# A change to a kernel

A Trainium2 kernel in raw Bass. Each change is traced through the code before it is run; then its result is given, and at the end why.

## The inputs

From the reference program:

~~~python
kernel_name = 'mk_xattn_ffn_d2_seqx_r4_48d137'
~~~

The reference program's inputs, by name, type and shape:

~~~text
x: float32 [32, 112, 256]
ctx_768: float32 [32, 375, 192]
L0_xattn_w_q: float32 [256, 256]
L0_xattn_b_q: float32 [256]
L0_xattn_w_k: float32 [192, 256]
L0_xattn_b_k: float32 [256]
L0_xattn_w_v: float32 [192, 256]
L0_xattn_b_v: float32 [256]
L0_xattn_w_o: float32 [256, 256]
L0_xattn_b_o: float32 [256]
L0_ffn_ln1_w: float32 [256]
L0_ffn_ln1_b: float32 [256]
L0_ffn_ln2_w: float32 [256]
L0_ffn_ln2_b: float32 [256]
L0_ffn_Wqkv: float32 [256, 768]
L0_ffn_bqkv: float32 [768]
L0_ffn_Wo: float32 [256, 256]
L0_ffn_bo: float32 [256]
L0_ffn_gate_W: float32 [256, 8]
L0_ffn_fc1_w: float32 [8, 1024, 256]
L0_ffn_fc1_b: float32 [8, 1024]
L0_ffn_fc2_w: float32 [8, 256, 1024]
L0_ffn_fc2_b: float32 [8, 256]
L1_xattn_Wq: float32 [256, 512]
L1_xattn_Wk: float32 [192, 512]
L1_xattn_Wv: float32 [192, 512]
L1_xattn_Wo: float32 [512, 256]
L1_xattn_bo: float32 [256]
L1_ffn_weight: float32 [256, 256]
L1_ffn_bias: float32 [256]
~~~

## The kernel

This version passes the check below. Parts that the changes do not touch are left out, as marked.

~~~python
from contextlib import ExitStack
import concourse.bass as bass
from concourse import mybir
F32 = mybir.dt.float32
BF16 = mybir.dt.bfloat16
U32 = mybir.dt.uint32
ALU = mybir.AluOpType
ACT = mybir.ActivationFunctionType
AX = mybir.AxisListType.X
NB = 32
T = 112
D = 256
CTX = 375
KC = 125
CK = 96
# ... lines 16 to 22 left out
MX = 32
MX_MAX = 7.5
def wait(eng, sem, value):
    if isinstance(value, int) and value <= 0:
        return
    eng.wait_ge(sem, value)
def exists(b, n=NB):
    return not isinstance(b, int) or 0 <= b < n
def over_batches(eng, step, before=1, after=1):
    for b in range(-before, 2):
        step(b, b % 2)
    with eng.Fori(1, NB // 2 - 1) as i:
        step(2 * i, 0)
        step(2 * i + 1, 1)
    for b in range(NB - 2, NB + after):
        step(b, b % 2)
# ... lines 39 to 47 left out
class Core:
    TURN, VALUE = 2, 3
    def __init__(self, nc, ctx, name, psum, units, heads, keys, chunk, vdim, place, mask=None, ident_bf=None):
        self.units, self.heads, self.keys, self.chunk = units, heads, keys, chunk
# ... lines 52 to 63 left out
        sem = lambda n: ctx.enter_context(nc.semaphore(f"{name}_{n}"))
# ... lines 65 to 75 left out
        self.values_ready = sem("values_ready")
    def wait_spread(self, eng, b, u):
        if self.wide:
            wait(eng, self.spread_dve, b * self.units + u + 1)
            wait(eng, self.spread_act, b * self.units + u + 1)
        else:
            wait(eng, self.spread_act if u % 2 else self.spread_dve, b * (self.units // 2) + u // 2 + 1)
# ... lines 83 to 104 left out
    def pe_values(self, pe, b, u, v):
        self.wait_spread(pe, b, u)
        for c in range(self.chunks):
            for j in range(self.heads):
                row, block = self.place(u, j)
# ... lines 110 to 113 left out
        last.then_inc(self.values_ready, 1)
# ... lines 115 to 132 left out
    def spread_of(self, u, half):
        to = self.probsT[u % 2][:, :, :, :].rearrange("p h c t -> p h (c t)")
        of = self.turned[u % len(self.turned)]
        return (to[:, half, :], of[:, half, :]) if self.wide else (to, of)
    def dve_spread(self, dve, b, u):
        n = b * self.units + u
        if self.wide or u % 2 == 0:
            dve.wait_ge(self.turned_ready, n + 1)
            wait(dve, self.values_ready, n - 1)
            dve.tensor_copy(*self.spread_of(u, 0)).then_inc(self.spread_dve, 1)
    def act_spread(self, act, b, u):
        n = b * self.units + u
        if self.wide or u % 2 == 1:
            act.wait_ge(self.turned_ready, n + 1)
            wait(act, self.values_ready, n - 1)
            act.activation(*self.spread_of(u, 1), ACT.Copy).then_inc(self.spread_act, 1)
# ... lines 149 to 156 left out
    def behind(self, b, u, lag):
        return (b, u - lag) if u >= lag else (b - 1, u - lag + self.units)
class Norm:
    def __init__(self, nc, ctx, name, consts):
        sb = lambda n, shape: ctx.enter_context(nc.sbuf_tensor(f"{name}_{n}", shape, F32))
        sem = lambda n: ctx.enter_context(nc.semaphore(f"{name}_{n}"))
# ... lines 163 to 166 left out
        self.rows_ready = sem("rows_ready")
# ... lines 168 to 180 left out
    def dve_apply(self, dve, n, out, rows):
        dve.wait_ge(self.rstd_ready, n + 1)
        dve.wait_ge(self.moments_ready, 3 * n + 3)
        dve.tensor_scalar(out, rows, self.moments[:, 0:1], self.rstd[:, 0:1], ALU.subtract, ALU.mult)\
           .then_inc(self.rows_ready, 1)
def row(ap, b):
    return ap[0:T, bass.ds(b, 1), :].rearrange("p a d -> p (a d)")
def cross_first(nc, mem, ctx_t, w, residual):
    H, HD = 16, 16
    U = H // 2
    with ExitStack() as ctx:
        sb = lambda n, shape, dt=F32: ctx.enter_context(nc.sbuf_tensor(f"a_{n}", shape, dt))
        sem = lambda n: ctx.enter_context(nc.semaphore(f"a_{n}"))
        ident, psum = mem["ident"], mem["psum"]
        proj = psum["proj"]
        head = lambda u, j: (u // 4, 2 * (u % 2) + j, (u // 2) % 2)
        core = Core(nc, ctx, "a", psum, U, 2, CTX, KC, 32,
                    lambda u, j: (32 * head(u, j)[1], 2 * head(u, j)[0] + head(u, j)[2]))
        norm = Norm(nc, ctx, "a_norm", mem)
        wq, wk, wv = sb("wq", [128, 2, D]), sb("wk", [CK, 2, D]), sb("wv", [CK, 2, D])
# ... lines 201 to 203 left out
        cT = [sb(f"cT{i}", [CK, 2, CTX]) for i in range(2)]
        xn = sb("xn", [T, D])
        xT = sb("xT", [128, 2, T])
        qT = [sb(f"qT{i}", [128, 2, 2, T]) for i in range(2)]
        kT = [sb(f"kT{i}", [128, 2, CTX]) for i in range(2)]
# ... lines 209 to 214 left out
        wo_in, x_in, c_in, slots_cleared = sem("wo_in"), [sem("x_in0"), sem("x_in1")], [sem("c_in0"), sem("c_in1")], mem["slots_cleared"]
        xT_mm, xT_ready = sem("xT_mm"), sem("xT_ready")
        q_mm, q_ready = sem("q_mm"), sem("q_ready")
        k_mm, k_ready = sem("k_mm"), sem("k_ready")
        v_mm, v_ready = sem("v_mm"), sem("v_ready")
        o_ready, op_mm, o_biased, x_ready = sem("o_ready"), sem("op_mm"), sem("o_biased"), sem("x_ready")
        with nc.Block() as block:
            @block.sync
            def _(sp):
                sp.dma_start(mem["ident"][:, :], w["ident"]).then_inc(weights_in, 16)
                sp.dma_start(residual[0:T, 0:2, :], w["x"].rearrange("b t d -> t b d")[:, 0:2, :]).then_inc(x_in[0], 16)
# ... lines 226 to 231 left out
                sp.dma_start(wk[:, :, :], w["L0_xattn_w_k"].rearrange("(k p) n -> p k n", p=CK)).then_inc(weights_in, 16)
                sp.dma_start(wv[:, :, :], w["L0_xattn_w_v"].rearrange("(k p) n -> p k n", p=CK)).then_inc(weights_in, 16)
                for b in range(2):
                    sp.dma_start(cT[b][:, :, :], ctx_t[b].rearrange("(k p) s -> p k s", p=CK)).then_inc(c_in[b], 16)
                sp.dma_start(residual[0:T, 2:NB, :], w["x"].rearrange("b t d -> t b d")[:, 2:NB, :]).then_inc(x_in[1], 16)
                sp.wait_ge(cleared, 3)
                for blk in range(4):
                    for r in range(4):
                        at = (8 * (blk // 2) + 2 * r + blk % 2) * HD
                        sp.dma_start(wo[32 * r:32 * r + HD, blk, :], w["L0_xattn_w_o"][at:at + HD, :]).then_inc(wo_in, 16)
# ... lines 242 to 245 left out
                def load(b, par):
                    sp.wait_ge(v_mm, 3 * (b - 1))
                    sp.dma_start(cT[par][:, :, :], ctx_t[bass.ds(b, 1)].rearrange("a (k p) s -> p (a k) s", p=CK))\
                      .then_inc(c_in[par], 16)
# ... lines 250 to 266 left out
            def _(act):
                act.wait_ge(bias_in, 80)
                def step(b, par):
                    nxt = b + 1
                    for u in range(U):
                        if u == 4 and exists(nxt):
                            act.wait_ge(xT_mm, nxt + 1)
                            wait(act, q_mm, nxt)
                            act.activation(xT[:, :, :].rearrange("p k t -> p (k t)"), proj[:, 0:2 * T], ACT.Copy)\
                               .then_inc(xT_ready, 1)
                        if exists(b):
                            core.act_exp(act, b, u)
                        if u in (3, 5) and exists(nxt):
                            t = (u - 3) // 2
                            act.wait_ge(k_mm, 2 * nxt + t + 1)
                            act.activation(kT[1 - par][:, t, :], proj[:, 0:CTX], ACT.Identity, bias=bk[:, t:t + 1])\
                               .then_inc(k_ready, 1)
# ... lines 284 to 286 left out
                        if u == 2 and exists(b - 1):
                            act.wait_ge(core.values_ready, b * U)
# ... lines 289 to 293 left out
            def _(dve):
# ... lines 295 to 300 left out
                def step(b, par):
# ... lines 302 to 304 left out
                    for u in range(U):
# ... lines 306 to 310 left out
                        if u < 3 and exists(b):
                            dve.wait_ge(v_mm, 3 * b + u + 1)
                            wait(dve, core.values_ready, (b - 1) * U)
                            dve.tensor_tensor(v[par][:, u, :, 0:HD], proj[0:KC, 0:D].rearrange("p (h d) -> p h d", h=H),
                                              bv[0:KC, :].rearrange("p (h d) -> p h d", h=H), ALU.add).then_inc(v_ready, 1)
                        if u == 2 and exists(nxt):
                            norm.dve_moments(dve, nxt, row(residual, nxt))
                        if u == 3 and exists(nxt):
                            wait(dve, xT_mm, nxt)
# ... lines 320 to 323 left out
                        if u == 6 and exists(nxt):
                            dve.wait_ge(q_mm, nxt + 1)
# ... lines 326 to 329 left out
                            last.then_inc(q_ready, 1)
                        if u == 4 and exists(b - 1):
                            dve.wait_ge(op_mm, b)
                            dve.tensor_tensor(o[:, :], proj[0:T, 0:D], bo[0:T, :], ALU.add).then_inc(o_biased, 1)
                            dve.wait_ge(o_biased, b)
                            x = row(residual, b - 1)
                            dve.tensor_tensor(x, x, o[:, :], ALU.add).then_inc(x_ready, 1)
                over_batches(dve, step)
            @block.tensor
            def _(pe):
                pe.wait_ge(weights_in, 64)
                def step(b, par):
# ... lines 342 to 348 left out
                    def v_of(buffer):
                        def of(u, j, c):
# ... lines 351 to 353 left out
                    def k_product(t):
                        for k in range(2):
                            last = pe.matmul(proj[:, 0:CTX], wk[:, k, t * 128:(t + 1) * 128], cT[1 - par][:, k, :],
                                             start=(k == 0), stop=(k == 1))
                        last.then_inc(k_mm, 1)
                    for u in range(U):
                        if exists(b):
                            if u == 0:
                                pe.wait_ge(q_ready, b + 1)
                                pe.wait_ge(k_ready, 2 * b + 2)
                            core.pe_scores(pe, b, u, q_of, k_of)
                        if u < 3 and exists(b):
                            wait(pe, v_ready, 3 * b + u)
# ... lines 367 to 369 left out
                            last.then_inc(v_mm, 1)
                        if u == 3 and exists(nxt):
                            pe.wait_ge(c_in[1 - par], 8 * (nxt + par + 1))
                            wait(pe, v_ready, 3 * b + 3)
                            k_product(0)
                        if u == 4 and exists(nxt):
                            pe.wait_ge(norm.rows_ready, nxt + 1)
                            pe.wait_ge(k_ready, 2 * nxt + 1)
                            for k in range(2):
                                last = pe.transpose(proj[:, k * T:(k + 1) * T], xn[:, k * 128:(k + 1) * 128], ident[0:T, 0:T])
                            last.then_inc(xT_mm, 1)
                        if u == 6 and exists(nxt):
                            pe.wait_ge(k_ready, 2 * nxt + 2)
# ... lines 383 to 386 left out
                            last.then_inc(q_mm, 1)
# ... lines 388 to 391 left out
                        if exists(at[0]):
                            if u == 3:
                                pe.wait_ge(v_ready, 3 * b + 3)
                                wait(pe, o_ready, b)
                            core.pe_values(pe, *at, v_of(par if u >= 3 else 1 - par))
                        if u == 4 and exists(b - 1):
                            pe.wait_ge(wo_in, 16 * 16)
                            pe.wait_ge(o_ready, b)
                            if exists(nxt):
                                pe.wait_ge(xT_ready, nxt + 1)
# ... lines 402 to 404 left out
                        if u == 5 and exists(nxt):
                            pe.wait_ge(xT_ready, nxt + 1)
# ... lines 407 to 409 left out
def self_attention(nc, mem, w, residual, rows, logits):
    H, HD = 16, 16
    U = H // 4
    with ExitStack() as ctx:
        sb = lambda n, shape, dt=F32: ctx.enter_context(nc.sbuf_tensor(f"s_{n}", shape, dt))
        sem = lambda n: ctx.enter_context(nc.semaphore(f"s_{n}"))
        ident, psum = mem["ident"], mem["psum"]
# ... lines 417 to 419 left out
        core = Core(nc, ctx, "s", psum, U, 4, T, T, 32, lambda u, j: (32 * j, u), causal, ident_bf)
# ... lines 421 to 432 left out
        qT = [sb(f"qT{i}", [128, 2, 2, T]) for i in range(2)]
        kT = [sb(f"kT{i}", [128, 2, T]) for i in range(2)]
# ... lines 435 to 442 left out
        q_mm, q_ready = sem("q_mm"), sem("q_ready")
        k_mm, k_ready = sem("k_mm"), sem("k_ready")
        v_mm, v_ready = sem("v_mm"), sem("v_ready")
        bqm_ready = sem("bqm_ready")
        o_ready, op_mm, o_biased, o_added = sem("o_ready"), sem("op_mm"), sem("o_biased"), sem("o_added")
        x_ready, n2_kept = sem("x_ready"), sem("n2_kept")
# ... lines 449 to 461 left out
        with nc.Block() as block:
            @block.sync
            def _(sp):
# ... lines 465 to 467 left out
                for blk in range(4):
                    for r in range(4):
                        at = (8 * (r // 2) + 2 * blk + r % 2) * HD
                        sp.dma_start(wo[32 * r:32 * r + HD, blk, :], w["L0_ffn_Wo"][at:at + HD, :]).then_inc(wo_in, 16)
            @block.gpsimd
            def _(pool):
                pool.memset(wo[:, :, :], 0.0).then_inc(cleared, 1)
                def step(b, par):
# ... lines 476 to 479 left out
                    if exists(b - 1):
                        pool.wait_ge(o_added, b)
                        x = row(residual, b - 1)
                        pool.tensor_tensor(x, x, row(rows, b - 1), ALU.add).then_inc(x_ready, 1)
                        norm_o.pool_rstd(pool, b - 1)
                    if exists(b - 2):
                        pool.wait_ge(norm_o.rows_ready, b - 1)
                        pool.tensor_tensor(held[:, :], mem["minus_half"][0:1, :], mem["minus_half"][0:1, :], ALU.add)
                        pool.tensor_copy(row(rows, b - 2), n2[:, :]).then_inc(n2_kept, 1)
                over_batches(pool, step, 2, 2)
            @block.scalar
            def _(act):
                act.wait_ge(weights_in, 16 * len(loads))
                act.wait_ge(bqm_ready, 1)
                def step(b, par):
                    nxt = b + 1
                    for u in range(U):
                        if u == 0 and exists(nxt):
                            act.wait_ge(nT_mm, nxt + 1)
                            wait(act, v_mm, nxt)
                            for k in range(2):
                                last = act.activation(nT[:, k, :], pa[:, k * T:(k + 1) * T], ACT.Identity,
                                                      scale=ln1w[:, k:k + 1], bias=ln1b[:, k:k + 1])
# ... lines 503 to 508 stand in the diff
                                for e in range(2):
                                    last = act.activation(qT[1 - par][:, t, e, :], pb[:, t * T:(t + 1) * T], ACT.Identity,
                                                          scale=mem["qmask"][:, e:e + 1], bias=bqm[:, t, e:e + 1])
                            last.then_inc(q_ready, 1)
                        if u == 2 and exists(nxt):
                            act.wait_ge(k_mm, nxt + 1)
                            for t in range(2):
# ... lines 516 to 524 stand in the diff
                            for k in range(2):
                                last = act.activation(n2T[:, k, :], pc[:, k * T:(k + 1) * T], ACT.Identity,
                                                      scale=ln2w[:, k:k + 1], bias=ln2b[:, k:k + 1])
                            last.then_inc(n2T_ready, 1)
                        if u == 2 and exists(b - 1):
                            act.wait_ge(core.values_ready, b * U)
                            wait(act, op_mm, b - 1)
                            act.activation(oT[:, :, :].rearrange("p k t -> p (k t)"), psum["out"][:, 0:4 * T], ACT.Copy)\
                               .then_inc(o_ready, 1)
                over_batches(act, step, 2, 2)
            @block.vector
            def _(dve):
# ... lines 537 to 543 left out
                        last = dve.tensor_tensor(bqm[:, t, e:e + 1], bqk[:, t:t + 1], mem["qmask"][:, e:e + 1], ALU.mult)
                last.then_inc(bqm_ready, 1)
                def step(b, par):
                    nxt, ahead = b + 1, b + 2
                    for u in range(U):
                        if exists(b):
                            core.dve_max(dve, b, u)
# ... lines 551 to 556 stand in the diff
                            norm_o.dve_apply(dve, b - 2, n2[:, :], row(rows, b - 2))
                        if exists(ahead):
                            if u == 1:
                                norm_u.dve_moments(dve, ahead, row(residual, ahead))
                            if u == 2:
                                norm_u.dve_apply(dve, ahead, row(rows, ahead), row(residual, ahead))
                                dve.wait_ge(norm_u.rows_ready, ahead + 1)
                                norm_n.dve_moments(dve, ahead, row(rows, ahead))
                            if u == 3:
                                wait(dve, nT_mm, ahead - 1)
                                norm_n.dve_apply(dve, ahead, nn[par][:, :], row(rows, ahead))
                        if u == 3 and exists(nxt):
                            dve.wait_ge(v_mm, nxt + 1)
                            wait(dve, core.values_ready, (nxt - 1) * U)
                            dve.tensor_tensor(v[1 - par][:, :, 0:HD], pb[0:T, 0:D].rearrange("p (h d) -> p h d", h=H),
                                              bv[0:T, :].rearrange("p (h d) -> p h d", h=H), ALU.add).then_inc(v_ready, 1)
# ... lines 573 to 581 stand in the diff
                            wait(dve, o_added, b - 1)
                            dve.tensor_tensor(o[:, :], pa[0:T, 0:D], bo[0:T, :], ALU.add).then_inc(o_biased, 1)
                            dve.wait_ge(o_biased, b)
                            dve.tensor_tensor(y, y, o[:, :], ALU.add).then_inc(o_added, 1)
                            dve.wait_ge(o_added, b)
                            norm_o.dve_moments(dve, b - 1, y)
                over_batches(dve, step, 2, 2)
            @block.tensor
            def _(pe):
                pe.wait_ge(weights_in, 16 * len(loads))
                def step(b, par):
                    nxt = b + 1
                    def q_of(u, j):
                        t, r, e = head(u, j)
                        return qT[par][32 * r:32 * r + 32, t, e, :]
                    def k_of(u, j):
                        t, r, _ = head(u, j)
                        return kT[par][32 * r:32 * r + 32, t, :]
                    def v_of(buffer):
                        def of(u, j, c):
                            t, r, e = head(u, j)
                            return v[buffer][:, 8 * t + 2 * r + e, :]
                        return of
# ... lines 605 to 611 left out
                    for u in range(U):
                        if exists(b):
                            if u == 0:
                                pe.wait_ge(q_ready, b + 1)
                                pe.wait_ge(k_ready, b + 1)
                            core.pe_scores(pe, b, u, q_of, k_of)
                        if u == 0 and exists(nxt):
                            pe.wait_ge(norm_n.rows_ready, nxt + 1)
                            wait(pe, o_biased, b - 1)
                            for k in range(2):
                                last = pe.transpose(pa[:, k * T:(k + 1) * T], nn[1 - par][:, k * 128:(k + 1) * 128], ident[0:T, 0:T])
                            last.then_inc(nT_mm, 1)
                        if u == 1 and exists(nxt):
                            pe.wait_ge(nT_ready, nxt + 1)
                            wait(pe, v_ready, b + 1)
                            qk_product(pb, 0, q_mm)
                        if u == 2 and exists(nxt):
                            qk_product(pa, 2, k_mm)
                        if u == 3 and exists(nxt):
                            pe.wait_ge(q_ready, nxt + 1)
                            for k in range(2):
                                last = pe.matmul(pb[0:T, 0:D], nT[:, k, :], wqkv[:, k, 2 * D:3 * D], start=(k == 0), stop=(k == 1))
                            last.then_inc(v_mm, 1)
# ... lines 635 to 642 left out
                        if u == 1 and exists(b - 2):
                            pe.wait_ge(norm_o.rows_ready, b - 1)
# ... lines 645 to 649 left out
                        if exists(at[0]):
                            if u == 3:
                                pe.wait_ge(v_ready, b + 1)
                                wait(pe, o_ready, b)
                            core.pe_values(pe, *at, v_of(par if u >= 3 else 1 - par))
                        if u == 3 and exists(b - 1):
                            pe.wait_ge(wo_in, 16 * 16)
                            pe.wait_ge(o_ready, b)
                            if exists(nxt):
                                pe.wait_ge(k_ready, nxt + 1)
# ... lines 660 to 663 left out
def quantise_steps(dve, link, out, x, ap, blocks, parts):
# ... lines 665 to 668 left out
    scale, inv, t, magic, q, d = ap["scale"], ap["inv"], ap["t"], ap["magic"], ap["q"], ap["d"]
# ... lines 670 to 685 left out
MX_LINKS = 12
def route(nc, mem, w, rows, logits):
    with ExitStack() as ctx:
        sb = lambda n, shape, dt=F32: ctx.enter_context(nc.sbuf_tensor(f"r_{n}", shape, dt))
        sem = lambda n: ctx.enter_context(nc.semaphore(f"r_{n}"))
        psum, ident = mem["psum"], mem["ident"]
# ... lines 692 to 699 left out
        before, ones = sb("before", [T, T]), sb("ones", [T, 128])
# ... lines 701 to 707 left out
              "scale": sb("scale", [128, D // MX]), "inv": sb("inv", [128, D // MX])}
# ... lines 709 to 712 left out
        turned = psum["scores"][0]
        with nc.Block() as block:
            @block.sync
            def _(sp):
                for dst, src in ((before[:, :], w["before"]), (expert_no[:, :], w["expert_no"]), (tile_no[:, :], w["tile_no"]),
                                 (wf[:, :].rearrange("p (k d) -> p k d", k=2), w["L1_ffn_weight"].rearrange("(k p) d -> p k d", p=128))):
# ... lines 719 to 737 left out
            def _(dve):
# ... lines 739 to 795 left out
                dve.tensor_copy(mem["wf_t"][:, :, :], turned[:, :, 0:D]).then_inc(w_out, 1)
# ... lines 797 to 805 left out
def experts(nc, mem, w, rows):
    with ExitStack() as ctx:
        sem = lambda n: ctx.enter_context(nc.semaphore(f"e_{n}"))
        psum, ident = mem["psum"], mem["ident"]
# ... lines 810 to 812 left out
        xT = [rows[:, 10 + i, :].rearrange("p (k t) -> p k t", k=2) for i in range(2)]
# ... lines 814 to 820 left out
        xT_mm, xT_ready = sem("xT_mm"), sem("xT_ready")
# ... lines 822 to 827 left out
        with nc.Block() as block:
            @block.sync
            def _(sp):
# ... lines 831 to 833 left out
                def step(t, par):
                    nxt = t + 1
                    if exists(nxt, MOE_TILES):
                        wait(sp, xT_mm, nxt - 1)
# ... lines 838 to 858 left out
            def _(dve):
                dve.wait_ge(bias_in, 32)
                def step(t, par):
# ... lines 862 to 866 left out
                    if exists(nxt, MOE_TILES):
                        dve.wait_ge(xT_mm, nxt + 1)
                        wait(dve, pre_mm, nxt - 1)
                        for k in range(2):
                            last = dve.tensor_scalar(xT[1 - par][:, k, :], x_ps[:, k * TILE:(k + 1) * TILE],
                                                     mem["ln2w"][:, k:k + 1], mem["ln2b"][:, k:k + 1], ALU.mult, ALU.add)
                        last.then_inc(xT_ready, 1)
                    if exists(t - 1, MOE_TILES):
# ... lines 875 to 878 left out
                        dve.tensor_tensor(y[1 - par], y_ps[:, 0:D], b2[:, bass.ds(e, 1), :].rearrange("p a d -> p (a d)"), ALU.add)\
# ... lines 880 to 882 left out
            def _(pe):
# ... lines 884 to 886 left out
                def step(t, par):
                    nxt = t + 1
                    if exists(t, MOE_TILES):
                        e = pe.value_load(mem["tile_expert"][0:1, bass.ds(t, 1)], min_val=0, max_val=NE - 1)
                        pe.wait_ge(xT_ready, t + 1)
                        wait(pe, pre_ready, t)
                        for half in range(2):
                            for k in range(2):
                                last = pe.matmul(pre_mm_out[:, half, :], xT[par][:, k, :],
# ... lines 896 to 898 left out
                    if exists(nxt, MOE_TILES):
                        pe.wait_ge(x_in[1 - par], 8 * (nxt + par + 1))
                        wait(pe, xT_ready, nxt)
                        for k in range(2):
                            last = pe.transpose(x_ps[:, k * TILE:(k + 1) * TILE], xg[1 - par][:, k * 128:(k + 1) * 128], ident[:, :])
                        last.then_inc(xT_mm, 1)
# ... lines 905 to 913 left out
                    if exists(t, MOE_TILES):
                        pe.wait_ge(pre_ready, t + 1)
                        wait(pe, h_ready, t)
                        for c in range(NCH):
                            last = pe.transpose(hidden_T[:, c // 4, (c % 4) * TILE:(c % 4 + 1) * TILE], pre[:, c * 128:(c + 1) * 128], ident[:, :])
                        last.then_inc(hT_mm, 1)
                over_tiles(pe, step)
def cross_last(nc, mem, ctx_t, w, residual, out):
    H, HD = 8, 64
    U = H // 2
    INNER = H * HD
    with ExitStack() as ctx:
        sb = lambda n, shape, dt=F32: ctx.enter_context(nc.sbuf_tensor(f"c_{n}", shape, dt))
# ... lines 927 to 932 stand in the diff
        wo = sb("wo", [128, 4, D])
        bo, bf = sb("bo", [128, D]), sb("bf", [128, D])
        cT = [sb(f"cT{i}", [CK, 2, CTX]) for i in range(2)]
        got = [[sb(f"got{i}{s}", [T, D]) for s in range(TOP)] for i in range(2)]
        held = sb("held", [1, 2])
        index = [[sb(f"index{i}{s}", [T, 1], U32) for s in range(TOP)] for i in range(2)]
        xn, xq, xd = sb("xn", [T, D]), sb("xq", [T, D]), sb("xd", [T, D])
        xT, xdT = sb("xT", [128, 2, T]), sb("xdT", [128, 2, T])
        qT = [sb(f"qT{i}", [128, 4, T]) for i in range(2)]
        kT = [sb(f"kT{i}", [128, 4, CTX]) for i in range(2)]
        v = [sb(f"v{i}", [KC, 3, INNER]) for i in range(2)]
        oT = sb("oT", [128, 4, T])
        o, f, fo = sb("o", [T, D]), sb("f", [T, D]), [sb("fo0", [T, D]), sb("fo1", [T, D])]
        mx = {n: sb(f"mx_{n}", [T, D // MX if n in ("scale", "inv") else D]) for n in ("scale", "inv", "t", "magic", "q", "d")}
        weights_in, c_in = sem("weights_in"), [sem("c_in0"), sem("c_in1")]
        got_in = [[sem(f"got_in{i}{s}") for s in range(TOP)] for i in range(2)]
        indexed, mixed_first, mixed = sem("indexed"), sem("mixed_first"), sem("mixed")
        xT_mm, xT_ready = sem("xT_mm"), sem("xT_ready")
        q_mm, q_ready = sem("q_mm"), sem("q_ready")
        k_mm, k_ready = sem("k_mm"), sem("k_ready")
        v_mm, v_ready = sem("v_mm"), sem("v_ready")
# ... lines 954 to 959 stand in the diff
            (wv[:, :, :], w["L1_xattn_Wv"].rearrange("(k p) n -> p k n", p=CK)),
            (wo[:, :, :], w["L1_xattn_Wo"].rearrange("(k p) n -> p k n", p=128)),
            (bo[:, :], w["L1_xattn_bo"].partition_broadcast(128)),
            (bf[:, :], w["L1_ffn_bias"].partition_broadcast(128)),
        ]
        with nc.Block() as block:
            @block.sync
            def _(sp):
                for b in range(2):
                    sp.dma_start(cT[b][:, :, :], ctx_t[b].rearrange("(k p) s -> p k s", p=CK)).then_inc(c_in[b], 16)
                for dst, src in loads:
                    sp.dma_start(dst, src).then_inc(weights_in, 16)
                def step(b, par):
                    if exists(b) and exists(b + 2):
                        sp.wait_ge(v_mm, 3 * (b + 1))
                        sp.dma_start(cT[par][:, :, :], ctx_t[bass.ds(b + 2, 1)].rearrange("a (k p) s -> p (a k) s", p=CK))\
                          .then_inc(c_in[par], 16)
                    if exists(b - 2):
                        sp.wait_ge(f_ready, b - 1)
                        sp.dma_start(out[bass.ds(b - 2, 1)].rearrange("a t d -> (a t) d"), fo[par][:, :]).then_inc(f_out[par], 16)
                over_batches(sp, step, 1, 2)
                for i in range(2):
                    sp.wait_ge(f_out[i], 16 * NB // 2)
            @block.gpsimd
            def _(pool):
                def fetch(b, par):
# ... lines 986 to 990 left out
                    pool.tensor_tensor(held[:, par:par + 1], mem["minus_half"][0:1, :], mem["minus_half"][0:1, :], ALU.add)
                    for s in range(TOP):
                        pool.indirect_dma_start(got[par][s][:, :], None, mem["expert_rows"],
                                                bass.IndirectOffsetOnAxis(ap=index[par][s][:, :], axis=0))\
                            .then_inc(got_in[par][s], 16)
                fetch(0, 0)
                def step(b, par):
                    if exists(b + 2):
# ... lines 999 to 1039 stand in the diff
                dve.wait_ge(weights_in, 16 * len(loads))
                def step(b, par):
                    nxt = b + 1
                    linked = [MX_LINKS * (b - 2)]
                    def link(instruction):
                        linked[0] = linked[0] + 1
                        instruction.then_inc(mx_step, 1)
                        dve.wait_ge(mx_step, linked[0])
                    rounding = quantise_steps(dve, link, xd, xq, mx, D // MX, T) if exists(b - 2) else []
                    for u in range(U):
                        if exists(b):
                            core.dve_max(dve, b, u)
# ... lines 1052 to 1061 stand in the diff
                                dve.wait_ge(got_in[1 - par][s], 8 * (nxt + par + 1))
                                if s > 0:
                                    dve.wait_ge(mixed_first, nxt + 1)
                                dve.scalar_tensor_tensor(x, got[1 - par][s][:, :], mem["gates"][s][:, bass.ds(nxt, 1)], x,
                                                         ALU.mult, ALU.add).then_inc(mixed_first if s == 0 else mixed, 1)
                            dve.wait_ge(mixed, nxt + 1)
                            norm.dve_moments(dve, nxt, x)
# ... lines 1069 to 1098 stand in the diff
                            dve.wait_ge(x_ready, b)
                            norm_f.dve_moments(dve, b - 1, x)
                over_batches(dve, step, 1, 2)
            @block.tensor
            def _(pe):
                pe.wait_ge(weights_in, 16 * len(loads))
                def step(b, par):
                    nxt = b + 1
                    q_of = lambda u, j: qT[par][64 * j:64 * j + 64, u, :]
# ... lines 1108 to 1186 stand in the diff
                            last.then_inc(op_mm, 1)
                over_batches(pe, step, 1, 2)
def program(nc, names, args, out):
    w = dict(zip(names, args))
    ctx_t = w["ctx_t"]
    with ExitStack() as ctx:
        sb = lambda n, shape, dt=F32: ctx.enter_context(nc.sbuf_tensor(n, shape, dt))
        sem = lambda n: ctx.enter_context(nc.semaphore(n))
        pb = lambda n, shape: ctx.enter_context(nc.psum_tensor(n, shape, F32))
        mem = {
            "psum": {"scores": [pb("ps_scores0", [128, 2, 512]), pb("ps_scores1", [128, 2, 512])],
                     "turned": pb("ps_turned", [128, 2, 512]), "out": pb("ps_out", [128, 512]), "proj": pb("ps_proj", [128, 512])},
            "ident": sb("ident", [128, 128]), "minus_half": sb("minus_half", [128, 1]), "qmask": sb("qmask", [128, 2]),
# ... lines 1200 to 1208 left out
        residual = sb("residual", [T, NB, D])
        logits = sb("logits", [T, NB, NE])
        with ExitStack() as first:
            mem["w1"] = first.enter_context(nc.sbuf_tensor("w1", [128, NE, 2, HID], F32))
            cross_first(nc, mem, ctx_t, w, residual)
            rows = first.enter_context(nc.sbuf_tensor("rows", [128, NB, D], F32))
            self_attention(nc, mem, w, residual, rows, logits)
# ... lines 1216 to 1218 left out
        cross_last(nc, mem, ctx_t, w, residual, out)
def kernel(**inputs):
# ... lines 1221 to 1232 left out
    a["ident"] = np.eye(128, dtype=np.float32)
# ... lines 1234 to 1249 left out
~~~

## The check

Each version is built for the chip and then run in the instruction-level simulator with its race detector on. The run must end, and the outputs must be finite and agree with the reference within bounds. A version can fail by a data race, a semaphore race, a deadlock, NaN or inf, wrong values, a read of memory that it has not written, or a refusal by the build. The simulator fills memory that was never written with NaN and refuses most reads of bytes that still belong to an earlier tile. The race detector takes semaphore waits and drains, with what follows from them, as order. Queue order serves between TensorE's matmuls and transposes, except in the row-tile case below; on another engine it does not order a compute instruction's write after an earlier compute instruction's read, whatever the distance. It also counts as data races, when nothing orders them, two engines on one PSUM bank and 32-partition quadrant, reads included; two matmuls from different row tiles of one tiling mode into one bank and quadrant; and two Pool instructions in which different Q7 cores both read or both write the same 16 partitions, the cores being counted from each operand's start partition. A wait on an engine's compute instruction covers its earlier compute instructions. Most reads of SBUF or PSUM bytes last written under another tensor's name are refused, padding included.

## Change 1, to the kernel above

~~~diff
--- before.py
+++ after.py
@@ -503,6 +503,9 @@
                             last.then_inc(nT_ready, 1)
                         if exists(b):
                             core.act_exp(act, b, u)
+                        at = core.behind(b, u, core.TURN)
+                        if exists(at[0]):
+                            core.act_spread(act, *at)
                         if u == 1 and exists(nxt):
                             act.wait_ge(q_mm, nxt + 1)
                             for t in range(2):
@@ -516,9 +519,6 @@
                                 last = act.activation(kT[1 - par][:, t, :], pa[:, t * T:(t + 1) * T], ACT.Identity,
                                                       bias=bqk[:, 2 + t:3 + t])
                             last.then_inc(k_ready, 1)
-                        at = core.behind(b, u, core.TURN)
-                        if exists(at[0]):
-                            core.act_spread(act, *at)
                         if u == 1 and exists(b - 2):
                             act.wait_ge(n2T_mm, b - 1)
                             wait(act, gate_mm, b - 2)
@@ -551,6 +551,9 @@
                         at = core.behind(b, u, 1)
                         if exists(at[0]):
                             core.dve_normalise(dve, *at)
+                        at = core.behind(b, u, core.TURN)
+                        if exists(at[0]):
+                            core.dve_spread(dve, *at)
                         if u == 0 and exists(b - 2):
                             wait(dve, n2T_mm, b - 2)
                             wait(dve, n2_kept, b - 2)
@@ -573,9 +576,6 @@
                         if u == 3 and exists(b - 2):
                             dve.wait_ge(gate_mm, b - 1)
                             dve.tensor_copy(row(logits, b - 2), pc[0:T, 0:NE]).then_inc(gate_ready, 1)
-                        at = core.behind(b, u, core.TURN)
-                        if exists(at[0]):
-                            core.dve_spread(dve, *at)
                         if u == 3 and exists(b - 1):
                             y = row(rows, b - 1)
                             dve.wait_ge(op_mm, b)
@@ -927,6 +927,7 @@
         sem = lambda n: ctx.enter_context(nc.semaphore(f"c_{n}"))
         ident, psum = mem["ident"], mem["psum"]
         proj = psum["proj"]
+        beside = psum["turned"][:, :, 3 * T:4 * T]
         core = Core(nc, ctx, "c", psum, U, 2, CTX, KC, 64, lambda u, j: (64 * j, u))
         norm, norm_f = Norm(nc, ctx, "c_norm", mem), Norm(nc, ctx, "c_norm_f", mem)
         wq, wk, wv = sb("wq", [128, 2, INNER]), sb("wk", [CK, 2, INNER]), sb("wv", [CK, 2, INNER])
@@ -954,6 +955,7 @@
         o_ready, op_mm, o_biased, x_ready = sem("o_ready"), sem("op_mm"), sem("o_biased"), sem("x_ready")
         mx_step, xd_ready, xdT_mm, xdT_ready = sem("mx_step"), sem("xd_ready"), sem("xdT_mm"), sem("xdT_ready")
         f_mm, f_biased, f_ready, f_out = sem("f_mm"), sem("f_biased"), sem("f_ready"), [sem("f_out0"), sem("f_out1")]
+        CUT = (0, 3, 8, MX_LINKS, MX_LINKS)
         loads = [
             (wq[:, :, :], w["L1_xattn_Wq"].rearrange("(k p) n -> p k n", p=128)),
             (wk[:, :, :], w["L1_xattn_Wk"].rearrange("(k p) n -> p k n", p=CK)),
@@ -999,41 +1001,52 @@
                         fetch(b + 2, par)
                     if exists(b + 1):
                         norm.pool_rstd(pool, b + 1)
+                    if exists(b - 2):
+                        pool.wait_ge(f_biased, b - 1)
+                        wait(pool, f_out[par], 8 * (b - 2 - par))
+                        pool.tensor_tensor(fo[par][:, :], f[:, :], row(residual, b - 2), ALU.add).then_inc(f_ready, 1)
                     if exists(b - 1):
                         norm_f.pool_rstd(pool, b - 1)
-                over_batches(pool, step)
+                over_batches(pool, step, 1, 2)
             @block.scalar
             def _(act):
+                def k_copy(b, to, tile):
+                    act.wait_ge(k_mm, 4 * b + tile + 1)
+                    act.activation(kT[to][:, tile, :], proj[:, 0:CTX], ACT.Copy).then_inc(k_ready, 1)
                 def step(b, par):
                     nxt = b + 1
                     for u in range(U):
+                        if u == 0 and exists(b):
+                            k_copy(b, par, 1)
                         if exists(b):
                             core.act_exp(act, b, u)
-                        if u == 3 and exists(nxt):
-                            act.wait_ge(q_mm, nxt + 1)
-                            act.activation(qT[1 - par][:, :, :].rearrange("p k t -> p (k t)"), proj[:, 0:4 * T], ACT.Copy,
-                                           scale=HD ** -0.5).then_inc(q_ready, 1)
                         at = core.behind(b, u, core.TURN)
                         if exists(at[0]):
                             core.act_spread(act, *at)
-                        if exists(nxt):
-                            act.wait_ge(k_mm, 4 * nxt + u + 1)
-                            act.activation(kT[1 - par][:, u, :], proj[:, 0:CTX], ACT.Copy).then_inc(k_ready, 1)
+                        if u < 3 and exists(b):
+                            act.wait_ge(v_mm, 3 * b + u + 1)
+                            wait(act, core.values_ready, (b - 1) * U)
+                            act.activation(v[par][:, u, :], proj[0:KC, 0:INNER], ACT.Copy).then_inc(v_ready, 1)
+                        if u < 2 and exists(b):
+                            k_copy(b, par, u + 2)
+                        if u == 2 and exists(nxt):
+                            k_copy(nxt, 1 - par, 0)
+                            act.wait_ge(xT_mm, nxt + 1)
+                            wait(act, q_mm, nxt)
+                            act.activation(xT[:, 1, :], beside[:, 1, :], ACT.Copy).then_inc(xT_ready, 1)
                         if u == 2 and exists(b - 1):
                             act.wait_ge(core.values_ready, b * U)
                             wait(act, op_mm, b - 1)
                             act.activation(oT[:, :, :].rearrange("p k t -> p (k t)"), psum["out"][:, 0:4 * T], ACT.Copy)\
                                .then_inc(o_ready, 1)
-                        if u == 2 and exists(nxt):
-                            act.wait_ge(xT_mm, nxt + 1)
-                            wait(act, q_mm, nxt)
-                            act.activation(xT[:, :, :].rearrange("p k t -> p (k t)"), proj[:, 0:2 * T], ACT.Copy)\
-                               .then_inc(xT_ready, 1)
-                        if u == 2 and exists(b - 2):
+                        if u == 3 and exists(nxt):
+                            act.wait_ge(q_mm, nxt + 1)
+                            act.activation(qT[1 - par][:, :, :].rearrange("p k t -> p (k t)"), proj[:, 0:4 * T], ACT.Copy,
+                                           scale=HD ** -0.5).then_inc(q_ready, 1)
+                        if u == 3 and exists(b - 2):
                             act.wait_ge(xdT_mm, b - 1)
                             wait(act, f_mm, b - 2)
-                            act.activation(xdT[:, :, :].rearrange("p k t -> p (k t)"), proj[:, 0:2 * T], ACT.Copy)\
-                               .then_inc(xdT_ready, 1)
+                            act.activation(xdT[:, 1, :], beside[:, 1, :], ACT.Copy).then_inc(xdT_ready, 1)
                 over_batches(act, step, 1, 2)
             @block.vector
             def _(dve):
@@ -1052,10 +1065,9 @@
                         at = core.behind(b, u, 1)
                         if exists(at[0]):
                             core.dve_normalise(dve, *at)
-                        if u < 3 and exists(b):
-                            dve.wait_ge(v_mm, 3 * b + u + 1)
-                            wait(dve, core.values_ready, (b - 1) * U)
-                            dve.tensor_copy(v[par][:, u, :], proj[0:KC, 0:INNER]).then_inc(v_ready, 1)
+                        at = core.behind(b, u, core.TURN)
+                        if exists(at[0]):
+                            core.dve_spread(dve, *at)
                         if u == 0 and exists(nxt):
                             x = row(residual, nxt)
                             for s in range(TOP):
@@ -1069,30 +1081,29 @@
                         if u == 1 and exists(nxt):
                             wait(dve, xT_mm, nxt)
                             norm.dve_apply(dve, nxt, xn[:, :], row(residual, nxt))
-                        at = core.behind(b, u, core.TURN)
-                        if exists(at[0]):
-                            core.dve_spread(dve, *at)
-                        if u == 0 and exists(b - 2):
-                            norm_f.dve_apply(dve, b - 2, xq[:, :], row(residual, b - 2))
-                            dve.wait_ge(norm_f.rows_ready, b - 1)
-                            for action in rounding[0:5]:
+                        if u == 2 and exists(nxt):
+                            dve.wait_ge(xT_mm, nxt + 1)
+                            wait(dve, q_mm, nxt)
+                            dve.tensor_copy(xT[:, 0, :], beside[:, 0, :]).then_inc(xT_ready, 1)
+                        if exists(b - 2):
+                            if u == 0:
+                                norm_f.dve_apply(dve, b - 2, xq[:, :], row(residual, b - 2))
+                                dve.wait_ge(norm_f.rows_ready, b - 1)
+                            for action in rounding[CUT[u]:CUT[u + 1]]:
                                 action()
-                        if u == 1 and exists(b - 2):
-                            for action in rounding[5:12]:
-                                action()
-                            wait(dve, xdT_mm, b - 2)
-                            rounding[12]().then_inc(xd_ready, 1)
-                        if u == 3 and exists(b - 2):
-                            dve.wait_ge(f_mm, b - 1)
-                            wait(dve, f_ready, b - 2)
-                            dve.tensor_tensor(f[:, :], proj[0:T, 0:D], bf[0:T, :], ALU.add).then_inc(f_biased, 1)
-                            dve.wait_ge(f_biased, b - 1)
-                            wait(dve, f_out[par], 8 * (b - 2 - par))
-                            dve.tensor_tensor(fo[par][:, :], f[:, :], row(residual, b - 2), ALU.add).then_inc(f_ready, 1)
+                            if u == 2:
+                                wait(dve, xdT_mm, b - 2)
+                                rounding[MX_LINKS]().then_inc(xd_ready, 1)
+                            if u == 3:
+                                dve.wait_ge(xdT_mm, b - 1)
+                                wait(dve, f_mm, b - 2)
+                                dve.tensor_copy(xdT[:, 0, :], beside[:, 0, :]).then_inc(xdT_ready, 1)
+                                dve.wait_ge(f_mm, b - 1)
+                                wait(dve, f_ready, b - 2)
+                                dve.tensor_tensor(f[:, :], proj[0:T, 0:D], bf[0:T, :], ALU.add).then_inc(f_biased, 1)
                         if u == 3 and exists(b - 1):
                             x = row(residual, b - 1)
                             dve.wait_ge(op_mm, b)
-                            wait(dve, x_ready, b - 1)
                             dve.tensor_tensor(o[:, :], proj[0:T, 0:D], bo[0:T, :], ALU.add).then_inc(o_biased, 1)
                             dve.wait_ge(o_biased, b)
                             dve.tensor_tensor(x, x, o[:, :], ALU.add).then_inc(x_ready, 1)
@@ -1108,79 +1119,81 @@
                     k_of = lambda u, j: kT[par][64 * j:64 * j + 64, u, :]
                     def v_of(buffer):
                         return lambda u, j, c: v[buffer][:, c, (2 * u + j) * HD:(2 * u + j + 1) * HD]
+                    def k_product(b, of, tile):
+                        for k in range(2):
+                            last = pe.matmul(proj[:, 0:CTX], wk[:, k, tile * 128:(tile + 1) * 128], cT[of][:, k, :],
+                                             start=(k == 0), stop=(k == 1))
+                        last.then_inc(k_mm, 1)
+                    def v_product(chunk):
+                        for k in range(2):
+                            last = pe.matmul(proj[0:KC, 0:INNER], cT[par][:, k, chunk * KC:(chunk + 1) * KC], wv[:, k, :],
+                                             start=(k == 0), stop=(k == 1))
+                        last.then_inc(v_mm, 1)
                     for u in range(U):
                         if exists(b):
                             if u == 0:
                                 pe.wait_ge(q_ready, b + 1)
-                                pe.wait_ge(k_ready, 4 * b + 4)
+                            pe.wait_ge(k_ready, 4 * b + u + 1)
                             core.pe_scores(pe, b, u, q_of, k_of)
-                        if u < 3 and exists(b):
                             if u == 0:
-                                wait(pe, f_biased, b - 2)
                                 wait(pe, o_biased, b - 1)
-                            elif exists(nxt):
-                                pe.wait_ge(k_ready, 4 * nxt + u)
-                            wait(pe, v_ready, 3 * b + u)
-                            for k in range(2):
-                                last = pe.matmul(proj[0:KC, 0:INNER], cT[par][:, k, u * KC:(u + 1) * KC], wv[:, k, :],
-                                                 start=(k == 0), stop=(k == 1))
-                            last.then_inc(v_mm, 1)
+                                k_product(b, par, 1)
+                            elif u < 3:
+                                pe.wait_ge(k_ready, 4 * b + u + 2)
+                                v_product(u)
                         if u == 3 and exists(nxt):
-                            pe.wait_ge(xT_ready, nxt + 1)
-                            wait(pe, xdT_ready, b - 1)
+                            pe.wait_ge(xT_ready, 2 * nxt + 2)
+                            pe.wait_ge(k_ready, 4 * nxt + 1)
                             for t in range(4):
                                 for k in range(2):
                                     last = pe.matmul(proj[:, t * T:(t + 1) * T], wq[:, k, t * 128:(t + 1) * 128], xT[:, k, :],
                                                      start=(k == 0), stop=(k == 1))
                             last.then_inc(q_mm, 1)
+                        core.wait_spread(pe, b, u - core.TURN - 1)
+                        if u == 2 and exists(nxt):
+                            wait(pe, xdT_ready, 2 * (b - 2))
+                            pe.wait_ge(norm.rows_ready, nxt + 1)
+                            for k in range(2):
+                                last = pe.transpose(beside[:, k, :], xn[:, k * 128:(k + 1) * 128], ident[0:T, 0:T])
+                            last.then_inc(xT_mm, 1)
+                        if u == 3 and exists(b - 2):
+                            pe.wait_ge(xd_ready, b - 1)
+                            for k in range(2):
+                                last = pe.transpose(beside[:, k, :], xd[:, k * 128:(k + 1) * 128], ident[0:T, 0:T])
+                            last.then_inc(xdT_mm, 1)
                         at = core.behind(b, u, core.TURN)
                         if exists(at[0]):
                             core.pe_turn(pe, *at, ident)
-                        if exists(nxt):
-                            if u == 0:
-                                pe.wait_ge(c_in[1 - par], 8 * (nxt + par + 1))
-                            if u == 3:
-                                pe.wait_ge(q_ready, nxt + 1)
-                            elif exists(b):
-                                pe.wait_ge(v_ready, 3 * b + u + 1)
-                            wait(pe, k_ready, 4 * nxt + u)
-                            for k in range(2):
-                                last = pe.matmul(proj[:, 0:CTX], wk[:, k, u * 128:(u + 1) * 128], cT[1 - par][:, k, :],
-                                                 start=(k == 0), stop=(k == 1))
-                            last.then_inc(k_mm, 1)
+                        if u == 0 and exists(b):
+                            pe.wait_ge(k_ready, 4 * b + 2)
+                            v_product(0)
                         at = core.behind(b, u, core.VALUE)
                         if exists(at[0]):
                             if u == 3:
                                 pe.wait_ge(v_ready, 3 * b + 3)
                                 wait(pe, o_ready, b)
                             core.pe_values(pe, *at, v_of(par if u >= 3 else 1 - par))
+                        if u < 2 and exists(b):
+                            pe.wait_ge(v_ready, 3 * b + u + 1)
+                            k_product(b, par, u + 2)
                         if u == 2 and exists(nxt):
-                            pe.wait_ge(norm.rows_ready, nxt + 1)
-                            pe.wait_ge(k_ready, 4 * nxt + 3)
-                            for k in range(2):
-                                last = pe.transpose(proj[:, k * T:(k + 1) * T], xn[:, k * 128:(k + 1) * 128], ident[0:T, 0:T])
-                            last.then_inc(xT_mm, 1)
-                        if u == 2 and exists(b - 2):
-                            pe.wait_ge(xd_ready, b - 1)
+                            wait(pe, v_ready, 3 * b + 3)
+                            pe.wait_ge(c_in[1 - par], 8 * (nxt + par + 1))
+                            k_product(nxt, 1 - par, 0)
+                        if u == 3 and exists(b - 2):
+                            pe.wait_ge(xdT_ready, 2 * (b - 1))
                             if exists(nxt):
-                                pe.wait_ge(xT_ready, nxt + 1)
+                                pe.wait_ge(q_ready, nxt + 1)
                             elif exists(b):
                                 pe.wait_ge(v_ready, 3 * b + 3)
                             wait(pe, o_biased, b - 1)
-                            for k in range(2):
-                                last = pe.transpose(proj[:, k * T:(k + 1) * T], xd[:, k * 128:(k + 1) * 128], ident[0:T, 0:T])
-                            last.then_inc(xdT_mm, 1)
-                        if u == 3 and exists(b - 2):
-                            pe.wait_ge(xdT_ready, b - 1)
-                            if exists(nxt):
-                                pe.wait_ge(k_ready, 4 * nxt + 4)
                             for k in range(2):
                                 last = pe.matmul(proj[0:T, 0:D], xdT[:, k, :], mem["wf_t"][:, k, :], start=(k == 0), stop=(k == 1))
                             last.then_inc(f_mm, 1)
                         if u == 3 and exists(b - 1):
                             pe.wait_ge(o_ready, b)
                             if exists(nxt):
-                                pe.wait_ge(k_ready, 4 * nxt + 4)
+                                pe.wait_ge(q_ready, nxt + 1)
                             wait(pe, f_biased, b - 1)
                             for k in range(4):
                                 last = pe.matmul(proj[0:T, 0:D], oT[:, k, :], wo[:, k, :], start=(k == 0), stop=(k == 3))
~~~

### Trace

1. Hunks, in the diff's order.
 - Self-attention ACT: `act_spread` moves ahead of the q and k copies.
 - Self-attention DVE: `dve_spread` moves ahead of `norm_o.dve_apply` and, at u=3, ahead of the v and logits copies.
 - `beside` names columns 336:448 of both `turned` banks.
 - `CUT` splits the rounding over units.
 - Pool takes the final `fo` add and runs through `over_batches(pool, step, 1, 2)`.
 - ACT takes the v copies and half 1 of xT and xdT.
 - DVE takes half 0 of xT and xdT.
 - PE: k tiles 1 to 3 are made in their own batch, both small transposes go to `beside`, and a bare `core.wait_spread(pe, b, u - core.TURN - 1)` appears.

2. Self-attention order. Does an earlier spread wait on a turn that needs something later on the same queue? At u=1, PE needs `nT_ready`, which ACT issues at u=0. At u=3, PE asks for `v_ready, b + 1` only before `pe_values`, and that count came from the step before. The printed lines show no cycle. The turn call itself is in left-out lines.

3. Columns of `beside`. The context has 3 chunks of 125 keys, and each turned chunk is T=112 wide, so a unit fills 3*112 = 336 columns of a 512-column bank. `3 * T:4 * T` is 336:448, which is disjoint and inside the bank. Bytes alone are not enough, since the PSUM page of the Trainium skill makes bank and quadrant the unit of collision.

4. Bank order around the xT transposes, middle trip b=5. At u=2 PE waits for 4*5 - 1 + 1 = 20 spreads, so units 0..19 have left the banks. It then transposes into `beside` and turns unit 20. DVE runs `dve_spread` for (5,0) first, waiting `turned_ready` 21, and only then copies `beside[:, 0, :]`. ACT does the same with half 1. So neither reads during the turn. The next PE write to these banks is at u=3, after `pe.wait_ge(xT_ready, 2 * nxt + 2)` = 14, which is both copies for batches 0 to 6.

5. Do DVE and ACT meet in one bank? `spread_of` gives half 0 to DVE and half 1 to ACT in wide mode, and the `beside` copies split alike. The line setting `wide` is left out; with it true, the banks stay apart.

6. The xdT transposes at u=3. They follow the `xT_ready` wait and `wait_spread(pe, 5, 0)` = 21. The turn of (5,1) comes next, and both copies follow their spread of that turn. `pe.wait_ge(xdT_ready, 2 * (b - 1))` = 8 stands before the f product, hence before the next step's turn. The ordering holds.

7. The single `proj` bank, b=5, in PE order:
 - k tile 1 comes after `q_ready` 6 and `o_biased` 4, and the o product before it had waited on `f_biased`.
 - v0 waits `k_ready` 22, and k2 waits `v_ready` 16.
 - v1 waits `k_ready` 23, and k3 waits `v_ready` 17.
 - v2 waits `k_ready` 24, and tile 0 of batch 6 waits `v_ready` 18.
 - q waits `k_ready` 25, f waits `q_ready` 7, and o waits `f_biased` 4.

 Every reader is waited for before the next write. ACT issues its copies in that same order, so its queue does not block PE here.

8. Batch -1 as the first trip. At u=2 `wait_spread(pe, -1, -1)` is -4 and is skipped. PE transposes xn, then waits `c_in[0]` for 8*(0+1+1) = 16 and makes k tile 0. ACT copies tile 0, then xT half 1; DVE copies half 0. At u=3 q waits `xT_ready` 2 and `k_ready` 1. At b=0 u=0 the scores need `k_ready` 1, which is met. The start runs.

9. The removed `wait(dve, x_ready, b - 1)`. Could `o` be overwritten while the earlier add still reads it? The previous step ended with `dve.wait_ge(x_ready, b)` ahead of `norm_f.dve_moments`, so the count was already seen. It closes.

10. The Pool add. `f` is complete by `f_biased`. DVE rewrites it only after `wait(dve, f_ready, b - 2)`. The store from `fo[par]` is covered by `f_out[par]`, with 8*(b-2-par) increments demanded: at b=4, 16, the first store. Operands are in SBUF, which Pool may access.

11. `cT` reuse. The load of b+2 waits `v_mm` 3*(b+1). The third v product comes after k tile 3 on PE, and a wait on a PE instruction covers earlier ones. The buffer is free.

12. `CUT` = (0, 3, 8, 12, 12) covers links 0..11 once, and at u=2 `rounding[MX_LINKS]()` is the last action after `wait(dve, xdT_mm, b - 2)`. The link counter, 12 per batch, is unchanged by the cuts.

13. Last trips. `over_batches(pe, step, 1, 2)` runs b up to NB+1 = 33. The new wait stands directly in `for u in range(U)`, with no `exists` around it. What does it ask for once the batches have ended? Spreads are issued only under `if exists(at[0])`, for b 0..31 and u 0..3: 4*32 = 128 on each of `spread_dve` and `spread_act` in wide mode.
 - b=32, u=0: argument -3, value 128-3+1 = 126.
 - b=32, u=1: 127.
 - b=32, u=2: 128, met by the spread of (31,3), whose turn PE issued at u=1.
 - b=32, u=3: argument 0, value 129.

 `wait` skips only values of 0 or less, and `b` is a plain integer 32 here. No printed line raises either semaphore to 129.

14. Would the other mode of `wait_spread` save it? With `wide` false, argument 0 waits on `spread_dve` for 32*2 + 0 + 1 = 65, and that engine issues 64. Were that trip somehow passed, b=33 u=0 would ask 132-3+1 = 130 in wide mode. So the result does not depend on the hidden line.

15. Who stalls with PE? At b=32 u=3, the transposes of xd for batch 30 stand behind the wait, so `xdT_mm` stays at 30. DVE and ACT wait for 31. Then `f_mm`, `f_biased` and `f_ready` stop, and the sync queue never stores the last two batches.

16. Weighing. The checked `beside` and `proj` accesses are ordered by waits, subject to the left-out bank assignment, so no earlier race is in sight. The unguarded spread wait exceeds its total on every schedule, at b=32 u=3. The forecast is a hang near the end of the last block.

Verdict before the run: it deadlocks (chance of passing: 3 in 100).

### Result

The version deadlocked.

~~~text
DeadlockException: Deadlock detected!
simulate(): machine quiescent with 5 timeline(s) still parked — deadlock:
  The program has branches, so an instruction said to be still to come may never run.
  Core 0: PE is stuck at I-8489 (EventSemaphore, just before kernel.py:1162): c_spread_dve (Sem206) is 128 and must be >= 129. Everything found on this core that adds to it has run; DVE I-7474 (TensorCopy, kernel.py:142) is the last in program order.
  Core 0: SP is stuck at I-6136 (DMACopy, kernel.py:981): c_f_ready (Sem243) is 30 and must be >= 31. PL I-6306 (TensorTensor, kernel.py:1007) would add 1, but comes 1 instruction after I-6305, where PL is stuck; 1 more instruction would add to it.
  Core 0: ACT is stuck at I-6712 (EventSemaphore, just before kernel.py:1049): c_xdT_mm (Sem239) is 30 and must be >= 31. PE I-8491 (Matmult, kernel.py:1162) would add 1, but comes 2 instructions after I-8489, where PE is stuck; 1 more instruction would add to it.
  Core 0: PL is stuck at I-6305 (EventSemaphore, just before kernel.py:1007): c_f_biased (Sem242) is 30 and must be >= 31. DVE I-7500 (TensorTensor, kernel.py:1103) would add 1, but comes 3 instructions after I-7496, where DVE is stuck; 1 more instruction would add to it.
  Core 0: DVE is stuck at I-7496 (EventSemaphore, just before kernel.py:1100): c_xdT_mm (Sem239) is 30 and must be >= 31. PE I-8491 (Matmult, kernel.py:1162) would add 1, but comes 2 instructions after I-8489, where PE is stuck; 1 more instruction would add to it.
~~~

## Trying a fix

Step 13 found it: PE's bare `core.wait_spread(pe, b, u - core.TURN - 1)` asks for 129 at b=32, u=3, while `c_spread_dve` ends at 128. The SP, ACT, PL and DVE stalls follow as in step 15. A guard on the unit's own batch is needed.

~~~diff
--- before.py
+++ after.py
@@ -1150,5 +1150,7 @@
                                                      start=(k == 0), stop=(k == 1))
                             last.then_inc(q_mm, 1)
-                        core.wait_spread(pe, b, u - core.TURN - 1)
+                        at = core.behind(b, u, core.TURN + 1)
+                        if exists(at[0]):
+                            core.wait_spread(pe, *at)
                         if u == 2 and exists(nxt):
                             wait(pe, xdT_ready, 2 * (b - 2))
~~~

`behind` with lag 3 names the same unit, so every real wait keeps its value. At b=32 the units (31,1) to (31,3) ask for 126 to 128, and later trips ask nothing. The wait for 128 already precedes both last xd transposes. The tail counts close: `xdT_ready` 62 and 64, `f_biased` 31 and 32. What remains is a race or wrong value that the hang hid, perhaps in left-out lines; that looks unlikely. Chance of passing: 88 in 100.

The patched version passed the check.

The run confirms that the guard removes the hang and that nothing hidden behind it fails the check; the patched version was not run on a chip. The patch cures the fault and gives up nothing of the change: each wait for an existing unit keeps its value, and only those for units past the last batch go. The printed lines show no other place to mend. The run tested the change's hunks together, so none is proven alone.

## Why change 1 failed

A wait above the total of all increments never ends. The rule comes from the code and the message. Before the change this step had no such wait: the small transposes went to `proj`, and the printed `pe_values` calls, which also wait for spreads, stood under `if exists(at[0])`. A chip (not run) would hang too, since the code has no further increment; the Trainium skill's page on debugging hangs names unsatisfiable semaphore waits as a cause.

The trace in hindsight. Step 13 decided it, and the message matches it in semaphore, trip and values. Step 15 named the stalled chain, which the message bears out.

Steps 3, 4 and 5 leaned on left-out lines for the turn's column layout and for `wide`. The request of 129 settles `wide` as true, since the other form would ask for 65. Step 2 rested partly on the unseen turn. The failing run passed through self-attention without a deadlock, and the patched version keeps that reordering along with the `beside` and `proj` accesses; its pass clears them for the simulator only.

To carry over. When a wait is added to a pipelined step that runs past the last batch, compare its largest request on those trailing trips with the total increments that the guarded producers can make. A helper that skips values of 0 or less covers the first trips only.
